# A change to a kernel

A Trainium2 kernel in Tile for eight cores. Each change is traced through the code before it is run; then its result is given, and at the end why.

## The inputs

From the reference program:

~~~python
kernel_name = 'mk_adj_resnorm_d2_adj_r2_614c04'
~~~

The reference program's inputs, by name, type and shape, before any split over the cores:

~~~text
x: bfloat16 [8, 1024, 128]
adj: bfloat16 [1024, 1024]
L0_gnn_Theta1: bfloat16 [640, 128]
L0_gnn_bias: bfloat16 [128]
L1_gnn_W: bfloat16 [128, 128]
L1_gnn_a_src: bfloat16 [128, 1]
L1_gnn_a_dst: bfloat16 [128, 1]
~~~

## The kernel

This version passes the check below.

~~~python
import concourse.bass as bass
import concourse.tile as tile
from concourse import mybir
from concourse.masks import make_identity
F32 = mybir.dt.float32
BF = mybir.dt.bfloat16
ALU = mybir.AluOpType
ACT = mybir.ActivationFunctionType
ENG = mybir.EngineType
P = 128
T = 8
N = 1024
PARTS = [(0, 4), (4, 8)]
def input_shard_spec():
    return {"x": (("core_a", "core_b", "hbm"), None, None)}
def kernel(tc, ins, outs):
    nc = tc.nc
    x, adj = ins["x"], ins["adj"]
    theta, bias = ins["L0_gnn_Theta1"], ins["L0_gnn_bias"]
    W, a_src, a_dst = ins["L1_gnn_W"], ins["L1_gnn_a_src"], ins["L1_gnn_a_dst"]
    out = outs[0]
    mm = nc.tensor.matmul
    with (
        tc.tile_pool(name="c", bufs=1) as c,
        tc.tile_pool(name="w", bufs=3) as wk,
        tc.tile_pool(name="pt", bufs=2, space=bass.MemoryType.PSUM) as pt,
        tc.tile_pool(name="pm", bufs=6, space=bass.MemoryType.PSUM) as pm,
        tc.manual_schedule(engines={ENG.PE, ENG.DVE, ENG.Activation}),
    ):
        xn = c.tile([P, T, P], BF, name="xn")
        nc.sync.dma_start(out=xn[:], in_=x[0].rearrange("(p t) f -> p t f", t=T))
        A = [c.tile([P, N], BF, name=f"A{t}") for t in range(T)]
        adjv = adj[:, :].rearrange("(p t) w -> p t w", t=T)
        for t in range(T):
            nc.sync.dma_start(out=A[t][:], in_=adjv[:, t, :])
        Wt = c.tile([P, P], BF, name="Wt")
        nc.scalar.dma_start(out=Wt[:], in_=W[:, :])
        av = c.tile([P, 2], BF, name="av")
        nc.scalar.dma_start(out=av[:, 0:1], in_=a_src[:, :])
        nc.scalar.dma_start(out=av[:, 1:2], in_=a_dst[:, :])
        th = c.tile([P, 5, P], BF, name="th")
        nc.scalar.dma_start(out=th[:], in_=theta[:, :].rearrange("(k f) o -> f k o", f=P))
        nc.scalar.preload_act_table_set("natural_log_exp_and_others")
        warm = c.tile([P, 512], BF, name="warm")
        nc.vector.memset(warm[:], 0.0)
        brow = c.tile([P, 4, P], BF, name="brow")
        nc.vector.memset(brow[:], 0.0)
        onr = c.tile([P, P], BF, name="onr")
        nc.vector.memset(onr[:], 0.0)
        nc.vector.memset(onr[0:1, :], 1.0)
        eps = c.tile([P, 1], F32, name="eps")
        nc.vector.memset(eps[:], 1e-5)
        ident = c.tile([P, P], BF, name="ident")
        make_identity(nc, ident[:])
        nid = c.tile([P, P], BF, name="nid")
        nc.gpsimd.tensor_scalar(nid[:], ident[:], -1.0, None, ALU.mult)
        cm = c.tile([P, P], BF, name="cm")
        nc.gpsimd.tensor_scalar(cm[:], ident[:], -1.0 / P, None, ALU.add)
        nc.gpsimd.dma_start(out=brow[0:1, :, :], in_=bias[:].unsqueeze(0).unsqueeze(0).to_broadcast([1, 4, P]))
        wps = pm.tile([P, 512], F32, name="wps", tag="m")
        for k in range(6):
            mm(wps[:], lhsT=warm[:, 0:P], rhs=warm[:], start=True, stop=True)
        Wx = c.tile([P, P], BF, name="Wx")
        wp = pt.tile([P, 2, P], F32, name="wp", tag="t")
        mm(wp[:, 0, :], lhsT=cm[:], rhs=Wt[:], start=True, stop=True)
        mm(wp[:, 1, :], lhsT=Wt[:], rhs=cm[:], start=True, stop=True)
        wT = c.tile([P, P], BF, name="wT")
        nc.vector.tensor_copy(wT[:], wp[:, 1, :])
        nc.vector.tensor_copy(Wx[:], wp[:, 0, :])
        wa = c.tile([P, 2], BF, name="wa")
        wa_ps = pt.tile([P, 2], F32, name="wa_ps", tag="t")
        mm(wa_ps[:], lhsT=wT[:], rhs=av[:], start=True, stop=True)
        nc.vector.tensor_copy(wa[:], wa_ps[:])
        t24 = c.tile([P, P], F32, name="t24")
        nc.gpsimd.tensor_add(t24[:], th[:, 2, :], th[:, 4, :])
        thA = c.tile([P, P], BF, name="thA")
        nc.gpsimd.tensor_sub(thA[:], th[:, 0, :], t24[:])
        thB = c.tile([P, P], BF, name="thB")
        nc.gpsimd.tensor_add(thB[:], th[:, 1, :], th[:, 3, :])
        thC = c.tile([P, P], BF, name="thC")
        nc.gpsimd.tensor_scalar(thC[:], t24[:], 2.0, None, ALU.mult)
        xT = c.tile([P, T, P], BF, name="xT")
        x1_ps = [pm.tile([P, 512], F32, name=f"x1_ps{h}", tag="m") for h in range(2)]
        z_ps = [pm.tile([P, 4, P], F32, name=f"z_ps{h}", tag="m") for h in range(2)]
        y_ps = [pm.tile([P, 4, P], F32, name=f"y_ps{h}", tag="m") for h in range(2)]
        mk = [c.tile([P, N], BF, name=f"mk{t}") for t in range(T)]
        mT = c.tile([P, T, T, P], BF, name="mT")
        def strided(tl, t):
            return tl[:].rearrange("p (q s) -> p q s", s=T)[:, :, t]
        def mask_tile(t):
            nc.vector.tensor_scalar(mk[t][:], A[t][:], 0.0, None, ALU.is_gt)
            nc.vector.tensor_tensor(strided(mk[t], t), strided(A[t], t), nid[:], ALU.is_gt)
        def mask_transpose(t):
            m_ps = pt.tile([P, T, P], BF, name="m_ps", tag="t")
            for s in range(T):
                nc.tensor.transpose(m_ps[:, s, :], strided(mk[t], s), ident[:])
            if t in (1, 4, 7):
                nc.vector.tensor_copy(mT[:, :, t, :], m_ps[:])
            else:
                nc.scalar.copy(mT[:, :, t, :], m_ps[:])
        for t in range(T):
            for h in range(2):
                mm(x1_ps[h][:], lhsT=xn[:, t, :], rhs=A[t][:, h * 512:(h + 1) * 512], start=(t == 0), stop=(t == T - 1))
            mask_tile(t)
            if t == 0:
                xT_ps = pt.tile([P, T, P], BF, name="xT_ps", tag="t")
                for k in range(T):
                    nc.tensor.transpose(xT_ps[:, k, :], xn[:, k, :], ident[:])
                nc.scalar.copy(xT[:], xT_ps[:])
            else:
                if t == 5:
                    for h in range(2):
                        mm(z_ps[h][:], lhsT=onr[:], rhs=brow[:], start=True, stop=False, skip_group_check=True)
                        for k in range(4):
                            mm(z_ps[h][:, k, :], lhsT=xT[:, h * 4 + k, :], rhs=thA[:], start=False, stop=False, skip_group_check=True)
                            mm(y_ps[h][:, k, :], lhsT=xT[:, h * 4 + k, :], rhs=thB[:], start=(k == 0), stop=False, skip_group_check=True)
                mask_transpose(t - 1)
        x1 = c.tile([P, T, P], BF, name="x1")
        for h in range(2):
            src = x1_ps[h][:].rearrange("f (p t) -> f t p", t=T)
            dst = x1[:, :, h * 64:(h + 1) * 64]
            if h == 0:
                nc.scalar.copy(dst, src)
            else:
                nc.vector.tensor_copy(dst, src)
        mask_transpose(T - 1)
        y = c.tile([P, T, P], BF, name="y")
        for t in range(T):
            mm(y_ps[t // 4][:, t % 4, :], lhsT=x1[:, t, :], rhs=thC[:], start=False, stop=True, skip_group_check=True)
        nc.scalar.copy(y[:, 0:4, :], y_ps[0][:])
        nc.vector.tensor_copy(y[:, 4:8, :], y_ps[1][:])
        r = c.tile([P, T, P], BF, name="r")
        rT = c.tile([P, T, P], BF, name="rT")
        xp = c.tile([P, T, P], BF, name="xp")
        R = c.tile([P, T, P], BF, name="R")
        hv = c.tile([P, T, P + 1], BF, name="hv")
        q = c.tile([P, T], F32, name="q")
        v = c.tile([P, T], F32, name="v")
        vr = c.tile([P, T], F32, name="vr")
        rs = c.tile([P, T], F32, name="rs")
        nm = c.tile([P, T], F32, name="nm")
        Rc = c.tile([P, T], BF, name="Rc")
        ee = c.tile([P, T, 2], F32, name="ee")
        def hop2(h, s0, s1):
            for s in range(s0, s1):
                for k in range(4):
                    mm(z_ps[h][:, k, :], lhsT=strided(A[s], h * 4 + k), rhs=y[:, s, :], start=False, stop=(s == T - 1), skip_group_check=True)
        def stats(src, nt, rs_ap, nm_ap):
            st = wk.tile([P, nt, 6], F32, name="st", tag="st")
            mv = wk.tile([P, nt, 2], F32, name="mv", tag="mv")
            for k in range(nt):
                nc.vector.bn_stats(st[:, k, :], src(k))
            for k in range(nt):
                nc.vector.bn_aggr(mv[:, k, :], st[:, k, :])
            nc.scalar.activation(rs_ap, mv[:, :, 1], ACT.Ln, bias=eps[:])
            nc.scalar.activation(rs_ap, rs_ap, ACT.Exp, scale=-0.5)
            nc.vector.scalar_tensor_tensor(nm_ap, mv[:, :, 0], -1.0, rs_ap, ALU.mult, ALU.mult)
        def ln1_a(h):
            hs = slice(h * 4, h * 4 + 4)
            nc.vector.scalar_tensor_tensor(r[:, hs, :], z_ps[h][:], 0.0, xn[:, hs, :], ALU.max, ALU.add)
            tp = pt.tile([P, 4, P], BF, name="tp", tag="t")
            for k in range(4):
                nc.tensor.transpose(tp[:, k, :], r[:, h * 4 + k, :], ident[:])
            nc.scalar.copy(rT[:, hs, :], tp[:])
            stats(lambda k: r[:, h * 4 + k, :], 4, rs[:, hs], nm[:, hs])
        def ln1_b(h):
            hs = slice(h * 4, h * 4 + 4)
            e_ps = pt.tile([P, 4, 2], F32, name="e_ps", tag="t")
            for k in range(4):
                mm(e_ps[:, k, :], lhsT=rT[:, h * 4 + k, :], rhs=wa[:], start=True, stop=True)
            nc.vector.tensor_tensor(ee[:, hs, :], e_ps[:], rs[:, hs].unsqueeze(2).to_broadcast([P, 4, 2]), ALU.mult)
            nc.scalar.activation(Rc[:, hs], ee[:, hs, 0], ACT.Exp, scale=0.8)
            nc.scalar.activation(q[:, hs], ee[:, hs, 1], ACT.Exp, scale=-0.8)
            nc.scalar.activation(v[:, hs], ee[:, hs, 1], ACT.Exp)
            R_ps = pm.tile([P, 4, P], F32, name="R_ps", tag="m")
            for k in range(4):
                mm(R_ps[:, k, :], lhsT=Rc[:, h * 4 + k:h * 4 + k + 1].to_broadcast([P, P]), rhs=ident[:], start=True, stop=True)
            h_ps = pm.tile([P, 4, P], F32, name="h_ps", tag="m")
            for k in range(4):
                mm(h_ps[:, k, :], lhsT=rT[:, h * 4 + k, :], rhs=Wx[:], start=True, stop=True)
            nc.scalar.copy(R[:, hs, :], R_ps[:])
            nc.vector.tensor_tensor(vr[:, hs], v[:, hs], rs[:, hs], ALU.mult)
            nc.vector.tensor_copy(hv[:, hs, P:P + 1], v[:, hs].unsqueeze(2))
            for k in range(4):
                t = h * 4 + k
                nc.scalar.activation(hv[:, t, 0:P], h_ps[:, k, :], ACT.Copy, scale=vr[:, t:t + 1])
            for k in range(4):
                t = h * 4 + k
                nc.gpsimd.tensor_scalar(xp[:, t, :], r[:, t, :], rs[:, t:t + 1], nm[:, t:t + 1], ALU.mult, ALU.add)
        hop2(0, 0, 8)
        hop2(1, 0, 4)
        ln1_a(0)
        hop2(1, 4, 8)
        ln1_a(1)
        ln1_b(0)
        ln1_b(1)
        def attend(i0, i1):
            nt = i1 - i0
            nb = (nt + 2) // 3
            at = [pm.tile([P, 3, P + 1], F32, name="at_ps", tag="m") for _ in range(nb)]
            for s in range(T):
                pr = wk.tile([P, nt, P], BF, name="pr", tag="pr")
                nc.vector.tensor_scalar(pr[:], R[:, i0:i1, :], q[:, s:s + 1], None, ALU.max)
                pp = wk.tile([P, nt, P], BF, name="pp", tag="pp")
                nc.vector.tensor_tensor(pp[:], pr[:], mT[:, s, i0:i1, :], ALU.mult)
                for k in range(nt):
                    mm(at[k // 3][:, k % 3, :], lhsT=pp[:, k, :], rhs=hv[:, s, :], start=(s == 0 and k % 3 == 0), stop=(s == T - 1), skip_group_check=True)
            return at
        def epilogue(part, i0, i1, at):
            nt = i1 - i0
            rd = wk.tile([P, nt], F32, name="rd", tag="rd")
            for b in range(len(at)):
                w = min(3, nt - 3 * b)
                nc.vector.reciprocal(rd[:, 3 * b:3 * b + w], at[b][:, 0:w, P])
            E = wk.tile([P, nt, P], BF, name="E", tag="E")
            G = wk.tile([P, nt, P], BF, name="G", tag="G")
            for k in range(nt):
                nc.scalar.activation(E[:, k, :], at[k // 3][:, k % 3, 0:P], ACT.Exp, scale=rd[:, k:k + 1])
                nc.scalar.activation(G[:, k, :], at[k // 3][:, k % 3, 0:P], ACT.Relu, scale=rd[:, k:k + 1])
            nc.vector.tensor_scalar(E[:], E[:], 1.0, None, ALU.min)
            r2 = pm.tile([P, nt, P], F32, name="r2", tag="m")
            mm(r2[:], lhsT=ident[:], rhs=xp[:, i0:i1, :], start=True, stop=False)
            mm(r2[:], lhsT=ident[:], rhs=G[:], start=False, stop=False)
            mm(r2[:], lhsT=ident[:], rhs=E[:], start=False, stop=True)
            rs2 = wk.tile([P, nt], F32, name="rs2", tag="rs2")
            nm2 = wk.tile([P, nt], F32, name="nm2", tag="nm2")
            stats(lambda k: r2[:, k, :], nt, rs2[:], nm2[:])
            ot = c.tile([P, nt, P], BF, name=f"ot{part}")
            for k in range(nt):
                if k % 2 == 0:
                    nc.vector.tensor_scalar(ot[:, k, :], r2[:, k, :], rs2[:, k:k + 1], nm2[:, k:k + 1], ALU.mult, ALU.add)
                else:
                    nc.scalar.activation(ot[:, k, :], r2[:, k, :], ACT.Identity, scale=rs2[:, k:k + 1], bias=nm2[:, k:k + 1])
            every = c.tile([P, 8, nt, P], BF, name=f"every{part}")
            with tc.collective(replica_groups=[list(range(8))], shared_outs=[every[:]], sems=1) as cc:
                (recv,) = cc.sems
                inc = cc.remote_dma_broadcast_einops(every[:], ot[:], remote_sem=recv, repeat="R p t f -> S p R t f")
                cc.wait_inc(recv, inc, acquire=[every[:]])
            ov = out[:, :, :].rearrange("b (p t) f -> p b t f", t=T)
            for b in range(2):
                nc.sync.dma_start(out=ov[:, 4 * b:4 * b + 4, i0:i1, :], in_=every[:, 4 * b:4 * b + 4, :, :])
        ats = []
        for (i0, i1) in PARTS:
            ats.append(attend(i0, i1))
        for part, (i0, i1) in enumerate(PARTS):
            epilogue(part, i0, i1, ats[part])
~~~

## The check

Each version is built for the chip and then run in the instruction-level simulator with its race detector on. The run must end, and the outputs must be finite and agree with the reference within bounds. A version can fail by a data race, a semaphore race, a deadlock, NaN or inf, wrong values, a read of memory that it has not written, or a refusal by the build. The simulator fills memory that was never written with NaN and refuses most reads of bytes that still belong to an earlier tile. Tile gives a tile its slot at its first write; tiles of one tag take their slots in the order in which the code first writes them, while other ready work may be reordered; a deadlock over slots is found when the kernel is built.

## Change 1, to the kernel above

~~~diff
--- before.py
+++ after.py
@@ -10,7 +10,76 @@
 P = 128
 T = 8
 N = 1024
-PARTS = [(0, 4), (4, 8)]
+PARTS = [(0, 3), (3, 6), (6, 8)]
+VERBOSE = True
+ACT_S = [(5, 6, 7), (1, 3, 5, 7), (1, 3, 5, 7)]
+class Plan:
+    LAT = 0.14
+    def __init__(self, banks):
+        self.ops, self.names, self.banks = [], {}, banks
+    def op(self, name, eng, dur, fn, deps=(), uses=(), at=0.0):
+        assert name not in self.names, name
+        alts = {eng: dur} if isinstance(eng, str) else eng
+        self.names[name] = len(self.ops)
+        self.ops.append([name, alts, fn, tuple(deps), tuple(uses), at])
+    def run(self, held, start):
+        ops, names, lat = self.ops, self.names, self.LAT
+        n = len(ops)
+        succ = [[] for _ in ops]
+        for i, o in enumerate(ops):
+            for d in o[3]:
+                succ[names[d]].append(i)
+        prio = [0.0] * n
+        seen, topo = set(), []
+        def visit(i):
+            if i in seen:
+                return
+            seen.add(i)
+            for j in succ[i]:
+                visit(j)
+            topo.append(i)
+        for i in range(n):
+            visit(i)
+        for i in topo:
+            prio[i] = min(ops[i][1].values()) + max([prio[j] + lat for j in succ[i]], default=0.0)
+        users = {}
+        for i, o in enumerate(ops):
+            for k in o[4]:
+                users.setdefault(k, []).append(i)
+        end, when = {}, []
+        free = dict.fromkeys("PAVG", start)
+        live = {k: None for k in held}
+        bank_free = [start] * (self.banks - len(held))
+        left = set(range(n))
+        while left:
+            cand = []
+            for i in left:
+                name, alts, fn, deps, uses, at = ops[i]
+                if any(names[d] not in end for d in deps):
+                    continue
+                t = max([at] + [end[names[d]] + lat for d in deps])
+                need = [k for k in uses if k not in live]
+                if len(need) > len(bank_free):
+                    continue
+                if need:
+                    t = max([t] + sorted(bank_free)[:len(need)])
+                e, f, b = min((max(t, free[e]) + d, e, max(t, free[e])) for e, d in alts.items())
+                cand.append((b, i, e, f))
+            first = min(x[0] for x in cand)
+            b, i, f, e = max((x for x in cand if x[0] <= first + 0.06), key=lambda x: prio[x[1]])
+            name, alts, fn, deps, uses, at = ops[i]
+            for k in uses:
+                if k not in live:
+                    live[k] = None
+                    bank_free.remove(min(bank_free))
+            free[e] = f
+            end[i] = f
+            left.discard(i)
+            when.append((b, len(when), i, e))
+            for k in uses:
+                if all(j in end for j in users[k]):
+                    bank_free.append(max(end[j] for j in users[k]) + lat)
+        return [(b, ops[i][0], ops[i][2], e, end[i]) for b, _, i, e in sorted(when)]
 def input_shard_spec():
     return {"x": (("core_a", "core_b", "hbm"), None, None)}
 def kernel(tc, ins, outs):
@@ -22,13 +91,15 @@
     mm = nc.tensor.matmul
     with (
         tc.tile_pool(name="c", bufs=1) as c,
-        tc.tile_pool(name="w", bufs=3) as wk,
-        tc.tile_pool(name="pt", bufs=2, space=bass.MemoryType.PSUM) as pt,
-        tc.tile_pool(name="pm", bufs=6, space=bass.MemoryType.PSUM) as pm,
-        tc.manual_schedule(engines={ENG.PE, ENG.DVE, ENG.Activation}),
+        tc.tile_pool(name="w", bufs=4) as wk,
+        tc.tile_pool(name="pm", bufs=7, space=bass.MemoryType.PSUM) as pm,
+        tc.tile_pool(name="pd", bufs=1, space=bass.MemoryType.PSUM) as pd,
+        tc.manual_schedule(engines={ENG.PE, ENG.DVE, ENG.Activation, ENG.Pool}),
     ):
         xn = c.tile([P, T, P], BF, name="xn")
         nc.sync.dma_start(out=xn[:], in_=x[0].rearrange("(p t) f -> p t f", t=T))
+        th = c.tile([P, 5, P], BF, name="th")
+        nc.sync.dma_start(out=th[:], in_=theta[:, :].rearrange("(k f) o -> f k o", f=P))
         A = [c.tile([P, N], BF, name=f"A{t}") for t in range(T)]
         adjv = adj[:, :].rearrange("(p t) w -> p t w", t=T)
         for t in range(T):
@@ -38,8 +109,6 @@
         av = c.tile([P, 2], BF, name="av")
         nc.scalar.dma_start(out=av[:, 0:1], in_=a_src[:, :])
         nc.scalar.dma_start(out=av[:, 1:2], in_=a_dst[:, :])
-        th = c.tile([P, 5, P], BF, name="th")
-        nc.scalar.dma_start(out=th[:], in_=theta[:, :].rearrange("(k f) o -> f k o", f=P))
         nc.scalar.preload_act_table_set("natural_log_exp_and_others")
         warm = c.tile([P, 512], BF, name="warm")
         nc.vector.memset(warm[:], 0.0)
@@ -57,181 +126,266 @@
         cm = c.tile([P, P], BF, name="cm")
         nc.gpsimd.tensor_scalar(cm[:], ident[:], -1.0 / P, None, ALU.add)
         nc.gpsimd.dma_start(out=brow[0:1, :, :], in_=bias[:].unsqueeze(0).unsqueeze(0).to_broadcast([1, 4, P]))
-        wps = pm.tile([P, 512], F32, name="wps", tag="m")
-        for k in range(6):
-            mm(wps[:], lhsT=warm[:, 0:P], rhs=warm[:], start=True, stop=True)
-        Wx = c.tile([P, P], BF, name="Wx")
-        wp = pt.tile([P, 2, P], F32, name="wp", tag="t")
-        mm(wp[:, 0, :], lhsT=cm[:], rhs=Wt[:], start=True, stop=True)
-        mm(wp[:, 1, :], lhsT=Wt[:], rhs=cm[:], start=True, stop=True)
-        wT = c.tile([P, P], BF, name="wT")
-        nc.vector.tensor_copy(wT[:], wp[:, 1, :])
-        nc.vector.tensor_copy(Wx[:], wp[:, 0, :])
-        wa = c.tile([P, 2], BF, name="wa")
-        wa_ps = pt.tile([P, 2], F32, name="wa_ps", tag="t")
-        mm(wa_ps[:], lhsT=wT[:], rhs=av[:], start=True, stop=True)
-        nc.vector.tensor_copy(wa[:], wa_ps[:])
+        def keep_warm(n):
+            wps = pd.tile([P, 512], F32, name="wps", tag="d")
+            for _ in range(n):
+                mm(wps[:], lhsT=warm[:, 0:P], rhs=warm[:], start=True, stop=True)
+        keep_warm(5)
         t24 = c.tile([P, P], F32, name="t24")
-        nc.gpsimd.tensor_add(t24[:], th[:, 2, :], th[:, 4, :])
         thA = c.tile([P, P], BF, name="thA")
-        nc.gpsimd.tensor_sub(thA[:], th[:, 0, :], t24[:])
         thB = c.tile([P, P], BF, name="thB")
+        thC = c.tile([P, P], BF, name="thC")
         nc.gpsimd.tensor_add(thB[:], th[:, 1, :], th[:, 3, :])
-        thC = c.tile([P, P], BF, name="thC")
-        nc.gpsimd.tensor_scalar(thC[:], t24[:], 2.0, None, ALU.mult)
         xT = c.tile([P, T, P], BF, name="xT")
-        x1_ps = [pm.tile([P, 512], F32, name=f"x1_ps{h}", tag="m") for h in range(2)]
-        z_ps = [pm.tile([P, 4, P], F32, name=f"z_ps{h}", tag="m") for h in range(2)]
-        y_ps = [pm.tile([P, 4, P], F32, name=f"y_ps{h}", tag="m") for h in range(2)]
+        u = c.tile([P, T, P], BF, name="u")
+        y = c.tile([P, T, P], BF, name="y")
         mk = [c.tile([P, N], BF, name=f"mk{t}") for t in range(T)]
         mT = c.tile([P, T, T, P], BF, name="mT")
+        ps = {}
+        def bank(key, shape, dt=F32):
+            ps[key] = pm.tile(shape, dt, name=key, tag="m")
+            return ps[key]
         def strided(tl, t):
             return tl[:].rearrange("p (q s) -> p q s", s=T)[:, :, t]
-        def mask_tile(t):
-            nc.vector.tensor_scalar(mk[t][:], A[t][:], 0.0, None, ALU.is_gt)
-            nc.vector.tensor_tensor(strided(mk[t], t), strided(A[t], t), nid[:], ALU.is_gt)
-        def mask_transpose(t):
-            m_ps = pt.tile([P, T, P], BF, name="m_ps", tag="t")
-            for s in range(T):
-                nc.tensor.transpose(m_ps[:, s, :], strided(mk[t], s), ident[:])
-            if t in (1, 4, 7):
-                nc.vector.tensor_copy(mT[:, :, t, :], m_ps[:])
-            else:
-                nc.scalar.copy(mT[:, :, t, :], m_ps[:])
-        for t in range(T):
-            for h in range(2):
-                mm(x1_ps[h][:], lhsT=xn[:, t, :], rhs=A[t][:, h * 512:(h + 1) * 512], start=(t == 0), stop=(t == T - 1))
-            mask_tile(t)
-            if t == 0:
-                xT_ps = pt.tile([P, T, P], BF, name="xT_ps", tag="t")
-                for k in range(T):
-                    nc.tensor.transpose(xT_ps[:, k, :], xn[:, k, :], ident[:])
-                nc.scalar.copy(xT[:], xT_ps[:])
-            else:
-                if t == 5:
-                    for h in range(2):
-                        mm(z_ps[h][:], lhsT=onr[:], rhs=brow[:], start=True, stop=False, skip_group_check=True)
-                        for k in range(4):
-                            mm(z_ps[h][:, k, :], lhsT=xT[:, h * 4 + k, :], rhs=thA[:], start=False, stop=False, skip_group_check=True)
-                            mm(y_ps[h][:, k, :], lhsT=xT[:, h * 4 + k, :], rhs=thB[:], start=(k == 0), stop=False, skip_group_check=True)
-                mask_transpose(t - 1)
-        x1 = c.tile([P, T, P], BF, name="x1")
-        for h in range(2):
-            src = x1_ps[h][:].rearrange("f (p t) -> f t p", t=T)
-            dst = x1[:, :, h * 64:(h + 1) * 64]
-            if h == 0:
+        def half(h):
+            return slice(h * 4, h * 4 + 4)
+        def copy(e, dst, src):
+            if e == "A":
                 nc.scalar.copy(dst, src)
             else:
                 nc.vector.tensor_copy(dst, src)
-        mask_transpose(T - 1)
-        y = c.tile([P, T, P], BF, name="y")
-        for t in range(T):
-            mm(y_ps[t // 4][:, t % 4, :], lhsT=x1[:, t, :], rhs=thC[:], start=False, stop=True, skip_group_check=True)
-        nc.scalar.copy(y[:, 0:4, :], y_ps[0][:])
-        nc.vector.tensor_copy(y[:, 4:8, :], y_ps[1][:])
+        for h in range(2):
+            xt = bank(f"xT{h}", [P, 4, P], BF)
+            for k in range(4):
+                nc.tensor.transpose(xt[:, k, :], xn[:, h * 4 + k, :], ident[:])
+            copy("AV"[h], xT[:, half(h), :], xt[:])
+        nc.vector.tensor_add(t24[:], th[:, 2, :], th[:, 4, :])
+        nc.vector.tensor_scalar(thC[:], t24[:], 2.0, None, ALU.mult)
+        nc.gpsimd.tensor_sub(thA[:], th[:, 0, :], t24[:])
+        Wx = c.tile([P, P], BF, name="Wx")
+        wT = c.tile([P, P], BF, name="wT")
+        wa = c.tile([P, 2], BF, name="wa")
+        wp = bank("wp", [P, 2, P])
+        keep_warm(1)
+        mm(wp[:, 0, :], lhsT=cm[:], rhs=Wt[:], start=True, stop=True)
+        mm(wp[:, 1, :], lhsT=Wt[:], rhs=cm[:], start=True, stop=True)
+        keep_warm(1)
+        for h in range(2):
+            up = bank(f"u{h}", [P, 4, P])
+            for k in range(4):
+                mm(up[:, k, :], lhsT=xT[:, h * 4 + k, :], rhs=thC[:], start=(k == 0), stop=True, skip_group_check=True)
+            copy("AV"[h], u[:, half(h), :], up[:])
+        nc.scalar.copy(wT[:], wp[:, 1, :])
+        nc.scalar.copy(Wx[:], wp[:, 0, :])
+        for h in range(2):
+            yp = bank(f"y{h}", [P, 4, P])
+            for k in range(4):
+                mm(yp[:, k, :], lhsT=xT[:, h * 4 + k, :], rhs=thB[:], start=(k == 0), stop=False, skip_group_check=True)
+        for h in range(2):
+            zp = bank(f"z{h}", [P, 4, P])
+            mm(zp[:], lhsT=onr[:], rhs=brow[:], start=True, stop=False, skip_group_check=True)
         r = c.tile([P, T, P], BF, name="r")
         rT = c.tile([P, T, P], BF, name="rT")
         xp = c.tile([P, T, P], BF, name="xp")
         R = c.tile([P, T, P], BF, name="R")
+        dR = c.tile([P, T, P], BF, name="dR")
         hv = c.tile([P, T, P + 1], BF, name="hv")
+        chv = c.tile([P, T, P + 1], BF, name="chv")
         q = c.tile([P, T], F32, name="q")
         v = c.tile([P, T], F32, name="v")
         vr = c.tile([P, T], F32, name="vr")
+        cq = c.tile([P, T], F32, name="cq")
+        nb = c.tile([P, T], F32, name="nb")
         rs = c.tile([P, T], F32, name="rs")
-        nm = c.tile([P, T], F32, name="nm")
         Rc = c.tile([P, T], BF, name="Rc")
+        Rf = c.tile([P, T], F32, name="Rf")
         ee = c.tile([P, T, 2], F32, name="ee")
-        def hop2(h, s0, s1):
-            for s in range(s0, s1):
-                for k in range(4):
-                    mm(z_ps[h][:, k, :], lhsT=strided(A[s], h * 4 + k), rhs=y[:, s, :], start=False, stop=(s == T - 1), skip_group_check=True)
-        def stats(src, nt, rs_ap, nm_ap):
+        plan = Plan(7)
+        op = plan.op
+        MM = 0.06
+        def hop(dst, rhs, h, s):
+            for k in range(4):
+                mm(ps[f"{dst}{h}"][:, k, :], lhsT=strided(A[s], h * 4 + k), rhs=rhs[:, s, :], start=False, stop=(s == T - 1), skip_group_check=True)
+        def mask_gt(t):
+            nc.vector.tensor_scalar(mk[t][:], A[t][:], 0.0, None, ALU.is_gt)
+        def mask_diag(t):
+            nc.vector.tensor_tensor(strided(mk[t], t), strided(A[t], t), nid[:], ALU.is_gt)
+        def mask_tr(t, g):
+            mp = bank(f"m{t}{g}", [P, 4, P], BF)
+            for k in range(4):
+                nc.tensor.transpose(mp[:, k, :], strided(mk[t], g * 4 + k), ident[:])
+        def mask_ev(e, t, g):
+            copy(e, mT[:, half(g), t, :], ps[f"m{t}{g}"][:])
+        def zinit(h):
+            for k in range(4):
+                mm(ps[f"z{h}"][:, k, :], lhsT=xT[:, h * 4 + k, :], rhs=thA[:], start=False, stop=False, skip_group_check=True)
+        def wa_mm():
+            mm(bank("wa", [P, 2])[:], lhsT=wT[:], rhs=av[:], start=True, stop=True)
+        for s in range(T):
+            arr = 13.35 + 0.794 * s
+            for h in range(2):
+                op(f"hop1_{h}{s}", "P", 4 * MM, lambda e, h=h, s=s: hop("y", u, h, s), [f"hop1_{h}{s - 1}"] if s else [], [f"y{h}"], at=arr)
+            op(f"mg{s}", "V", 0.335, lambda e, s=s: mask_gt(s), at=arr)
+            op(f"md{s}", "V", 0.2, lambda e, s=s: mask_diag(s), [f"mg{s}"])
+            for g in range(2):
+                op(f"mt{s}{g}", "P", 4 * MM, lambda e, s=s, g=g: mask_tr(s, g), [f"md{s}"], [f"m{s}{g}"])
+                op(f"mT{s}{g}", {"A": 0.478, "V": 0.331}, None, lambda e, s=s, g=g: mask_ev(e, s, g), [f"mt{s}{g}"], [f"m{s}{g}"])
+        op("wa", "P", 0.05, lambda e: wa_mm(), [], ["wa"], at=15.0)
+        op("wac", "V", 0.07, lambda e: nc.vector.tensor_copy(wa[:], ps["wa"][:]), ["wa"], ["wa"])
+        for h in range(2):
+            op(f"zi{h}", "P", 4 * MM, lambda e, h=h: zinit(h), [], [f"z{h}"], at=14.5)
+            op(f"yv{h}", {"A": 0.478, "V": 0.598}, None, lambda e, h=h: copy(e, y[:, half(h), :], ps[f"y{h}"][:]), [f"hop1_{h}7"], [f"y{h}"])
+            for s in range(T):
+                op(f"hop2_{h}{s}", "P", 4 * MM, lambda e, h=h, s=s: hop("z", y, h, s), [f"yv{s // 4}", f"hop2_{h}{s - 1}" if s else f"zi{h}"], [f"z{h}"])
+        def stats(src, nt):
             st = wk.tile([P, nt, 6], F32, name="st", tag="st")
             mv = wk.tile([P, nt, 2], F32, name="mv", tag="mv")
             for k in range(nt):
                 nc.vector.bn_stats(st[:, k, :], src(k))
             for k in range(nt):
                 nc.vector.bn_aggr(mv[:, k, :], st[:, k, :])
-            nc.scalar.activation(rs_ap, mv[:, :, 1], ACT.Ln, bias=eps[:])
-            nc.scalar.activation(rs_ap, rs_ap, ACT.Exp, scale=-0.5)
-            nc.vector.scalar_tensor_tensor(nm_ap, mv[:, :, 0], -1.0, rs_ap, ALU.mult, ALU.mult)
-        def ln1_a(h):
-            hs = slice(h * 4, h * 4 + 4)
-            nc.vector.scalar_tensor_tensor(r[:, hs, :], z_ps[h][:], 0.0, xn[:, hs, :], ALU.max, ALU.add)
-            tp = pt.tile([P, 4, P], BF, name="tp", tag="t")
+            return mv
+        def rstd(dst, mv):
+            nc.scalar.activation(dst, mv[:, :, 1], ACT.Ln, bias=eps[:])
+            nc.scalar.activation(dst, dst, ACT.Exp, scale=-0.5)
+        mvs = {}
+        def f_r(h):
+            nc.vector.scalar_tensor_tensor(r[:, half(h), :], ps[f"z{h}"][:], 0.0, xn[:, half(h), :], ALU.max, ALU.add)
+        def f_t(h):
+            tp = bank(f"tp{h}", [P, 4, P], BF)
             for k in range(4):
                 nc.tensor.transpose(tp[:, k, :], r[:, h * 4 + k, :], ident[:])
-            nc.scalar.copy(rT[:, hs, :], tp[:])
-            stats(lambda k: r[:, h * 4 + k, :], 4, rs[:, hs], nm[:, hs])
-        def ln1_b(h):
-            hs = slice(h * 4, h * 4 + 4)
-            e_ps = pt.tile([P, 4, 2], F32, name="e_ps", tag="t")
-            for k in range(4):
-                mm(e_ps[:, k, :], lhsT=rT[:, h * 4 + k, :], rhs=wa[:], start=True, stop=True)
-            nc.vector.tensor_tensor(ee[:, hs, :], e_ps[:], rs[:, hs].unsqueeze(2).to_broadcast([P, 4, 2]), ALU.mult)
-            nc.scalar.activation(Rc[:, hs], ee[:, hs, 0], ACT.Exp, scale=0.8)
-            nc.scalar.activation(q[:, hs], ee[:, hs, 1], ACT.Exp, scale=-0.8)
-            nc.scalar.activation(v[:, hs], ee[:, hs, 1], ACT.Exp)
-            R_ps = pm.tile([P, 4, P], F32, name="R_ps", tag="m")
-            for k in range(4):
-                mm(R_ps[:, k, :], lhsT=Rc[:, h * 4 + k:h * 4 + k + 1].to_broadcast([P, P]), rhs=ident[:], start=True, stop=True)
-            h_ps = pm.tile([P, 4, P], F32, name="h_ps", tag="m")
-            for k in range(4):
-                mm(h_ps[:, k, :], lhsT=rT[:, h * 4 + k, :], rhs=Wx[:], start=True, stop=True)
-            nc.scalar.copy(R[:, hs, :], R_ps[:])
-            nc.vector.tensor_tensor(vr[:, hs], v[:, hs], rs[:, hs], ALU.mult)
-            nc.vector.tensor_copy(hv[:, hs, P:P + 1], v[:, hs].unsqueeze(2))
-            for k in range(4):
-                t = h * 4 + k
-                nc.scalar.activation(hv[:, t, 0:P], h_ps[:, k, :], ACT.Copy, scale=vr[:, t:t + 1])
-            for k in range(4):
-                t = h * 4 + k
-                nc.gpsimd.tensor_scalar(xp[:, t, :], r[:, t, :], rs[:, t:t + 1], nm[:, t:t + 1], ALU.mult, ALU.add)
-        hop2(0, 0, 8)
-        hop2(1, 0, 4)
-        ln1_a(0)
-        hop2(1, 4, 8)
-        ln1_a(1)
-        ln1_b(0)
-        ln1_b(1)
-        def attend(i0, i1):
+        def f_st(h):
+            mvs[h] = stats(lambda k: r[:, h * 4 + k, :], 4)
+        def f_e(h):
+            ep = bank(f"e{h}", [P, 4, 2])
+            for k in range(4):
+                mm(ep[:, k, :], lhsT=rT[:, h * 4 + k, :], rhs=wa[:], start=True, stop=True)
+        def f_h(h):
+            hp = bank(f"h{h}", [P, 4, P])
+            for k in range(4):
+                mm(hp[:, k, :], lhsT=rT[:, h * 4 + k, :], rhs=Wx[:], start=True, stop=True)
+        def f_ee(h):
+            nc.vector.tensor_tensor(ee[:, half(h), :], ps[f"e{h}"][:], rs[:, half(h)].unsqueeze(2).to_broadcast([P, 4, 2]), ALU.mult)
+        def f_R(h):
+            rp = bank(f"R{h}", [P, 4, P])
+            for k in range(4):
+                mm(rp[:, k, :], lhsT=Rc[:, h * 4 + k:h * 4 + k + 1].to_broadcast([P, P]), rhs=ident[:], start=True, stop=True)
+        def f_rec(h):
+            with nc.allow_low_precision(reason="bf16 matmul operand"):
+                nc.vector.reciprocal(hv[:, half(h), P:P + 1], rs[:, half(h)].unsqueeze(2))
+        for h in range(2):
+            hs = half(h)
+            op(f"r{h}", "V", 0.602, lambda e, h=h: f_r(h), [f"hop2_{h}7"], [f"z{h}"])
+            op(f"t{h}", "P", 4 * MM, lambda e, h=h: f_t(h), [f"r{h}"], [f"tp{h}"])
+            op(f"rT{h}", {"A": 0.478, "V": 0.331}, None, lambda e, h=h: copy(e, rT[:, half(h), :], ps[f"tp{h}"][:]), [f"t{h}"], [f"tp{h}"])
+            op(f"st{h}", "V", 1.1, lambda e, h=h: f_st(h), [f"r{h}"])
+            op(f"ln{h}", "A", 0.45, lambda e, h=h: rstd(rs[:, half(h)], mvs[h]), [f"st{h}"])
+            op(f"e{h}", "P", 0.1, lambda e, h=h: f_e(h), [f"rT{h}", "wac"], [f"e{h}"])
+            op(f"h{h}", "P", 4 * MM, lambda e, h=h: f_h(h), [f"rT{h}"], [f"h{h}"])
+            op(f"ee{h}", "V", 0.077, lambda e, h=h: f_ee(h), [f"ln{h}", f"e{h}"], [f"e{h}"])
+            op(f"xR{h}", "A", 0.097, lambda e, hs=hs: nc.scalar.activation(Rc[:, hs], ee[:, hs, 0], ACT.Exp, scale=0.8), [f"ee{h}"])
+            op(f"xv{h}", "A", 0.097, lambda e, hs=hs: nc.scalar.activation(v[:, hs], ee[:, hs, 1], ACT.Exp), [f"ee{h}"])
+            op(f"xq{h}", "A", 0.097, lambda e, hs=hs: nc.scalar.activation(q[:, hs], ee[:, hs, 1], ACT.Exp, scale=-0.8), [f"ee{h}"])
+            op(f"Rb{h}", "P", 4 * MM, lambda e, h=h: f_R(h), [f"xR{h}"], [f"R{h}"])
+            op(f"Rv{h}", {"A": 0.478, "V": 0.598}, None, lambda e, h=h: copy(e, R[:, half(h), :], ps[f"R{h}"][:]), [f"Rb{h}"], [f"R{h}"])
+            op(f"hv{h}", {"A": 0.478, "V": 0.598}, None, lambda e, h=h: copy(e, hv[:, half(h), 0:P], ps[f"h{h}"][:]), [f"h{h}"], [f"h{h}"])
+            op(f"rec{h}", "V", 0.094, lambda e, h=h: f_rec(h), [f"ln{h}"])
+            op(f"vr{h}", "V", 0.073, lambda e, hs=hs: nc.vector.tensor_tensor(vr[:, hs], v[:, hs], rs[:, hs], ALU.mult), [f"xv{h}"])
+            op(f"rf{h}", "V", 0.071, lambda e, hs=hs: nc.vector.tensor_copy(Rf[:, hs], Rc[:, hs]), [f"xR{h}"])
+            op(f"cq{h}", "V", 0.073, lambda e, hs=hs: nc.vector.tensor_tensor(cq[:, hs], q[:, hs], vr[:, hs], ALU.mult), [f"xq{h}", f"vr{h}"])
+            op(f"nb{h}", "V", 0.071, lambda e, hs=hs: nc.vector.tensor_scalar(nb[:, hs], cq[:, hs], -1.0, None, ALU.mult), [f"cq{h}"])
+        for t in range(T):
+            h = t // 4
+            if any(t in a for a in ACT_S):
+                op(f"c{t}", "G", 0.577, lambda e, t=t: nc.gpsimd.tensor_scalar(chv[:, t, :], hv[:, t, :], cq[:, t:t + 1], None, ALU.mult), [f"cq{h}", f"hv{h}", f"rec{h}"])
+            op(f"d{t}", "V", 0.163, lambda e, t=t: nc.vector.tensor_scalar(dR[:, t, :], ident[:], Rf[:, t:t + 1], None, ALU.mult), [f"rf{h}"])
+            op(f"x{t}", "G", 0.574, lambda e, t=t: nc.gpsimd.tensor_scalar(xp[:, t, :], r[:, t, :], rs[:, t:t + 1], None, ALU.mult), [f"ln{h}"])
+        tmp = {}
+        count = {}
+        def attn(p, lt, rhs, total):
+            i0, i1 = PARTS[p]
+            n = count.get(p, 0)
+            if n == 0:
+                bank(f"at{p}", [P, 3, P + 1])
+            count[p] = n + 1
+            for k in range(i1 - i0):
+                mm(ps[f"at{p}"][:, k, :], lhsT=lt(k), rhs=rhs, start=(n == 0 and k == 0), stop=(n == total - 1), skip_group_check=True)
+        def f_max(p, s):
+            i0, i1 = PARTS[p]
+            pr = tmp["pr", p, s] = wk.tile([P, i1 - i0, P], BF, name="pr", tag="pr")
+            nc.vector.tensor_scalar(pr[:], R[:, i0:i1, :], q[:, s:s + 1], vr[:, s:s + 1], ALU.max, ALU.mult)
+        def f_mul(p, s):
+            i0, i1 = PARTS[p]
+            pp = tmp["pp", p, s] = wk.tile([P, i1 - i0, P], BF, name="pp", tag="pp")
+            nc.vector.tensor_tensor(pp[:], tmp["pr", p, s][:], mT[:, s, i0:i1, :], ALU.mult)
+        def f_cR(p, s):
+            i0, i1 = PARTS[p]
+            cp = bank(f"c{p}{s}", [P, i1 - i0, P])
+            for k in range(i1 - i0):
+                mm(cp[:, k, :], lhsT=strided(mk[i0 + k], s), rhs=dR[:, i0 + k, :], start=True, stop=True)
+        def f_ca(p, s):
+            i0, i1 = PARTS[p]
+            pp = tmp["pp", p, s] = wk.tile([P, i1 - i0, P], BF, name="pa", tag="pa")
+            nc.scalar.activation(pp[:], ps[f"c{p}{s}"][:], ACT.Relu, scale=vr[:, s:s + 1], bias=nb[:, s:s + 1])
+        def f_g(p):
+            i0, i1 = PARTS[p]
             nt = i1 - i0
-            nb = (nt + 2) // 3
-            at = [pm.tile([P, 3, P + 1], F32, name="at_ps", tag="m") for _ in range(nb)]
-            for s in range(T):
-                pr = wk.tile([P, nt, P], BF, name="pr", tag="pr")
-                nc.vector.tensor_scalar(pr[:], R[:, i0:i1, :], q[:, s:s + 1], None, ALU.max)
-                pp = wk.tile([P, nt, P], BF, name="pp", tag="pp")
-                nc.vector.tensor_tensor(pp[:], pr[:], mT[:, s, i0:i1, :], ALU.mult)
-                for k in range(nt):
-                    mm(at[k // 3][:, k % 3, :], lhsT=pp[:, k, :], rhs=hv[:, s, :], start=(s == 0 and k % 3 == 0), stop=(s == T - 1), skip_group_check=True)
-            return at
-        def epilogue(part, i0, i1, at):
-            nt = i1 - i0
+            at = ps[f"at{p}"]
             rd = wk.tile([P, nt], F32, name="rd", tag="rd")
-            for b in range(len(at)):
-                w = min(3, nt - 3 * b)
-                nc.vector.reciprocal(rd[:, 3 * b:3 * b + w], at[b][:, 0:w, P])
-            E = wk.tile([P, nt, P], BF, name="E", tag="E")
-            G = wk.tile([P, nt, P], BF, name="G", tag="G")
-            for k in range(nt):
-                nc.scalar.activation(E[:, k, :], at[k // 3][:, k % 3, 0:P], ACT.Exp, scale=rd[:, k:k + 1])
-                nc.scalar.activation(G[:, k, :], at[k // 3][:, k % 3, 0:P], ACT.Relu, scale=rd[:, k:k + 1])
+            nc.vector.reciprocal(rd[:], at[:, 0:nt, P])
+            g = tmp["g", p] = wk.tile([P, nt, P], BF, name="g", tag="g")
+            nc.vector.tensor_tensor(g[:], at[:, 0:nt, 0:P], rd[:].unsqueeze(2).to_broadcast([P, nt, P]), ALU.mult)
+        def f_E(p):
+            i0, i1 = PARTS[p]
+            E = tmp["E", p] = wk.tile([P, i1 - i0, P], BF, name="E", tag="E")
+            nc.scalar.activation(E[:], tmp["g", p][:], ACT.Exp)
+        def f_G(p):
+            i0, i1 = PARTS[p]
+            G = tmp["G", p] = wk.tile([P, i1 - i0, P], BF, name="G", tag="G")
+            nc.vector.tensor_scalar(G[:], tmp["g", p][:], 0.0, None, ALU.max)
+        def f_m(p):
+            E = tmp["E", p]
             nc.vector.tensor_scalar(E[:], E[:], 1.0, None, ALU.min)
-            r2 = pm.tile([P, nt, P], F32, name="r2", tag="m")
-            mm(r2[:], lhsT=ident[:], rhs=xp[:, i0:i1, :], start=True, stop=False)
-            mm(r2[:], lhsT=ident[:], rhs=G[:], start=False, stop=False)
-            mm(r2[:], lhsT=ident[:], rhs=E[:], start=False, stop=True)
-            rs2 = wk.tile([P, nt], F32, name="rs2", tag="rs2")
-            nm2 = wk.tile([P, nt], F32, name="nm2", tag="nm2")
-            stats(lambda k: r2[:, k, :], nt, rs2[:], nm2[:])
-            ot = c.tile([P, nt, P], BF, name=f"ot{part}")
-            for k in range(nt):
-                if k % 2 == 0:
-                    nc.vector.tensor_scalar(ot[:, k, :], r2[:, k, :], rs2[:, k:k + 1], nm2[:, k:k + 1], ALU.mult, ALU.add)
+        def cut(p):
+            i0, i1 = PARTS[p]
+            na = (i1 - i0 + 1) // 2
+            return ((0, na), (na, i1 - i0))
+        def f_r2a(p):
+            i0, i1 = PARTS[p]
+            for b, (k0, k1) in enumerate(cut(p)):
+                r2 = bank(f"r2{p}{b}", [P, k1 - k0, P])
+                mm(r2[:], lhsT=ident[:], rhs=xp[:, i0 + k0:i0 + k1, :], start=True, stop=False)
+                mm(r2[:], lhsT=ident[:], rhs=tmp["G", p][:, k0:k1, :], start=False, stop=False)
+        def f_r2b(p):
+            for b, (k0, k1) in enumerate(cut(p)):
+                mm(ps[f"r2{p}{b}"][:], lhsT=ident[:], rhs=tmp["E", p][:, k0:k1, :], start=False, stop=True)
+        def r2_at(p, k):
+            b = 0 if k < cut(p)[0][1] else 1
+            return ps[f"r2{p}{b}"][:, k - cut(p)[b][0], :]
+        def f_st2(p):
+            i0, i1 = PARTS[p]
+            tmp["mv", p] = stats(lambda k: r2_at(p, k), i1 - i0)
+        def f_ln2(p):
+            i0, i1 = PARTS[p]
+            tmp["rs", p] = wk.tile([P, i1 - i0], F32, name="rs2", tag="rs2")
+            rstd(tmp["rs", p][:], tmp["mv", p])
+        def f_nm(p):
+            i0, i1 = PARTS[p]
+            tmp["nm", p] = wk.tile([P, i1 - i0], F32, name="nm2", tag="nm2")
+            nc.vector.scalar_tensor_tensor(tmp["nm", p][:], tmp["mv", p][:, :, 0], -1.0, tmp["rs", p][:], ALU.mult, ALU.mult)
+            tmp["ot", p] = c.tile([P, i1 - i0, P], BF, name=f"ot{p}")
+        def f_ot(e, p, b):
+            ot, rs2, nm2 = tmp["ot", p], tmp["rs", p], tmp["nm", p]
+            for k in range(*cut(p)[b]):
+                if e == "A":
+                    nc.scalar.activation(ot[:, k, :], r2_at(p, k), ACT.Identity, scale=rs2[:, k:k + 1], bias=nm2[:, k:k + 1])
                 else:
-                    nc.scalar.activation(ot[:, k, :], r2[:, k, :], ACT.Identity, scale=rs2[:, k:k + 1], bias=nm2[:, k:k + 1])
-            every = c.tile([P, 8, nt, P], BF, name=f"every{part}")
+                    nc.vector.tensor_scalar(ot[:, k, :], r2_at(p, k), rs2[:, k:k + 1], nm2[:, k:k + 1], ALU.mult, ALU.add)
+        def f_send(p):
+            i0, i1 = PARTS[p]
+            ot = tmp["ot", p]
+            every = c.tile([P, 8, i1 - i0, P], BF, name=f"every{p}")
             with tc.collective(replica_groups=[list(range(8))], shared_outs=[every[:]], sems=1) as cc:
                 (recv,) = cc.sems
                 inc = cc.remote_dma_broadcast_einops(every[:], ot[:], remote_sem=recv, repeat="R p t f -> S p R t f")
@@ -239,8 +393,47 @@
             ov = out[:, :, :].rearrange("b (p t) f -> p b t f", t=T)
             for b in range(2):
                 nc.sync.dma_start(out=ov[:, 4 * b:4 * b + 4, i0:i1, :], in_=every[:, 4 * b:4 * b + 4, :, :])
-        ats = []
-        for (i0, i1) in PARTS:
-            ats.append(attend(i0, i1))
-        for part, (i0, i1) in enumerate(PARTS):
-            epilogue(part, i0, i1, ats[part])
+        for p, (i0, i1) in enumerate(PARTS):
+            nt = i1 - i0
+            w = nt * P
+            act = ACT_S[p]
+            total = T + len(act)
+            hs_i = sorted({t // 4 for t in range(i0, i1)})
+            adds = []
+            for s in range(T):
+                h, g = s // 4, s // 4
+                mts = [f"mT{t}{g}" for t in range(i0, i1)]
+                if s in act:
+                    op(f"cR{p}{s}", "P", nt * MM, lambda e, p=p, s=s: f_cR(p, s), [f"d{t}" for t in range(i0, i1)] + [f"md{t}" for t in range(i0, i1)], [f"c{p}{s}"])
+                    op(f"ca{p}{s}", "A", 0.24 + w * 0.00083, lambda e, p=p, s=s: f_ca(p, s), [f"cR{p}{s}", f"nb{h}"], [f"c{p}{s}"])
+                    op(f"at{p}{s}", "P", nt * MM, lambda e, p=p, s=s, n=total: attn(p, lambda k: tmp["pp", p, s][:, k, :], hv[:, s, :], n), [f"ca{p}{s}", f"hv{h}", f"rec{h}"], [f"at{p}"])
+                    op(f"co{p}{s}", "P", nt * MM, lambda e, p=p, s=s, i0=i0, n=total: attn(p, lambda k: mT[:, s, i0 + k, :], chv[:, s, :], n), [f"c{s}"] + mts, [f"at{p}"])
+                    adds += [f"at{p}{s}", f"co{p}{s}"]
+                else:
+                    op(f"mx{p}{s}", "V", 0.19 + w * 0.00026, lambda e, p=p, s=s: f_max(p, s), [f"Rv{x}" for x in hs_i] + [f"vr{h}", f"xq{h}"])
+                    op(f"ml{p}{s}", "V", 0.07 + w * 0.00052, lambda e, p=p, s=s: f_mul(p, s), [f"mx{p}{s}"] + mts)
+                    op(f"at{p}{s}", "P", nt * MM, lambda e, p=p, s=s, n=total: attn(p, lambda k: tmp["pp", p, s][:, k, :], hv[:, s, :], n), [f"ml{p}{s}", f"hv{h}", f"rec{h}"], [f"at{p}"])
+                    adds.append(f"at{p}{s}")
+            r2k = [f"r2{p}0", f"r2{p}1"]
+            op(f"g{p}", "V", 0.28 + w * 0.00098, lambda e, p=p: f_g(p), adds, [f"at{p}"])
+            op(f"E{p}", "A", 0.095 + w * 0.00083, lambda e, p=p: f_E(p), [f"g{p}"])
+            op(f"G{p}", "V", 0.067 + w * 0.00026, lambda e, p=p: f_G(p), [f"g{p}"])
+            op(f"m{p}", "V", 0.067 + w * 0.00026, lambda e, p=p: f_m(p), [f"E{p}"])
+            op(f"r2a{p}", "P", 4 * nt * MM / 2, lambda e, p=p: f_r2a(p), [f"G{p}"] + [f"x{t}" for t in range(i0, i1)], r2k)
+            op(f"r2b{p}", "P", nt * MM, lambda e, p=p: f_r2b(p), [f"m{p}", f"r2a{p}"], r2k)
+            op(f"st2{p}", "V", 0.275 * nt, lambda e, p=p: f_st2(p), [f"r2b{p}"], r2k)
+            op(f"ln2{p}", "A", 0.45, lambda e, p=p: f_ln2(p), [f"st2{p}"])
+            op(f"nm{p}", "V", 0.07, lambda e, p=p: f_nm(p), [f"ln2{p}"])
+            for b in range(2):
+                n = cut(p)[b][1] - cut(p)[b][0]
+                op(f"ot{p}{b}", {"A": 0.344 * n, "V": 0.319 * n}, None, lambda e, p=p, b=b: f_ot(e, p, b), [f"nm{p}"], [r2k[b]])
+            op(f"send{p}", "G", 0.9, lambda e, p=p: f_send(p), [f"ot{p}0", f"ot{p}1"])
+        busy = 14.9
+        for b, name, fn, e, end in plan.run(["y0", "y1", "z0", "z1"], 14.9):
+            if e == "P":
+                if b - busy > 0.6:
+                    keep_warm(int((b - busy - 0.2) / 0.3))
+                busy = end
+            fn(e)
+            if VERBOSE:
+                print(f"{b:8.2f} {end:8.2f} {e} {name}")
~~~

### Trace

1. Hunks in order.
 - `PARTS` becomes three parts of 3, 3 and 2 tiles. `Plan`, a list scheduler, and `ACT_S` are new.
 - Pools: `w` goes from 3 to 4 bufs; PSUM becomes `pm` with 7 banks and `pd` with 1. `ENG.Pool` joins `manual_schedule`.
 - `th` loads from the sync queue.
 - Preamble: `keep_warm`, `xT`, `wp`, `u = x thC`, then `y0,y1,z0,z1` are opened.
 - Two hops, masks, first norm and the two head halves become `op(...)` entries.
 - Attention is split into a DVE path (`mx`, `ml`, tags `pr`, `pp`) and a PE/ACT path (`cR`, `ca`, tag `pa`, plus `co` with `chv`).
 - Epilogue: `g`, `E`, `G`, two `r2` banks, `send`.
 - At the end the plan is run and each `fn` is called in order of planned start.

2. First-hop algebra. Before, `y = xT thB + (A x) thC`. Now `u` holds `x thC`, and `hop("y", u, h, s)` adds `strided(A[s], h*4+k)` against `u[:, s, :]`. The sum runs over rows 8p+s for output column 8q+t, the same product reassociated. The opening `start=(k == 0)` clears the bank's bits; k = 1..3 then overwrite disjoint columns, as the Trainium skill on PSUM describes for groups sharing a bank. Closed.

3. Attention algebra. DVE path: `max(R, q)*vr*mT` against `hv`, whose last column is 1/rs. As vr = v*rs, the numerator is v*rs*h and the denominator v. Agrees.
 ACT path: `cR` gives mask*R, and `Relu(vr*c - q*vr)` gives vr*max(R-q,0) where the mask is 1, and 0 elsewhere. `co` adds mask*q*vr*hv. The sum is mask*vr*max(R,q)*hv. Agrees. `chv` is written for t in {1,3,5,6,7}, which covers every `s in act`.

4. `xp` loses `nm`. The dropped term is constant along a row, and the second norm subtracts the row mean. Closed.

5. PSUM banks. 7 + 1 = 8. `at` takes 3*129*4 = 1548 bytes, one bank; four fp32 tiles of 128 fill 2048 bytes. The plan holds `y0,y1,z0,z1` and hands out three more; a key's bank returns only after all its users end, plus `lat`. Emission is sorted by start, so at most seven banks are live at any point in the order. Could the `c0` banks starve the second half? z1, c05, c06, c07 and at0 make five, leaving two for `tp1`, `e1`, `h1`. `h1` is freed by `hv1` without needing `nb1`. No starvation shows.

6. Does the plan count SBUF slots? `uses` lists only PSUM keys such as `[f"at{p}"]`. The `mx` entry has no `uses`:
 `op(f"mx{p}{s}", "V", 0.19 + w * 0.00026, ... [f"Rv{x}" for x in hs_i] + [f"vr{h}", f"xq{h}"])`.
 Its body writes a new tile `wk.tile(..., name="pr", tag="pr")`, from a pool of `bufs=4`. The only reader is `ml`, also on "V". DVE is in `manual_schedule`, so its order is the emission order. If five `mx` come before the first of their `ml`, the fifth waits for a slot that only a later instruction of its own queue frees.

7. Does the plan emit `mx` in runs? Priority is `min(dur) + max(prio[succ] + lat)`. For w = 384, `mx` is about 0.29 and `ml` about 0.27, so prio(mx) = 0.29 + 0.14 + prio(ml). Parts 0 and 1 have the same width and tail, so every `ml` of these parts has the same priority, and every ready `mx` of them outranks every ready `ml`. Also, an `ml` is ready only 0.14 after its `mx`, beyond the 0.06 window. So while an `mx` of part 0 or 1 is ready, no `ml` is taken.

8. How many are ready together? Part 0 has `mx` for s = 0..4 (5, 6, 7 are in `act`); part 1 for s = 0, 2, 4, 6. After `Rv0`, `vr0`, `xq0`, the four `mx00..mx03` are ready at once and take all four slots. A fifth comes if `mx04` (needs `vr1`, `xq1`) or a part 1 `mx` (needs `Rv1`) is ready before these are drained.

9. Distance between the halves. hop2_0 and hop2_1 have equal priority tails, so after one step of h=0 the matching step of h=1 ranks higher; they alternate and end about 0.24 apart. `r1` outranks `st0`, so `r0, r1, st0, st1` follow on DVE and half 1 trails by about 1.1. Let T0 and T1 be the ends of `xR0`, `xR1`. `Rb0` ends near T0+0.38 and `Rv0` near T0+1.0, so `mx00` is ready near T0+1.14.
 From T1+0.24 DVE also receives `rf1`, `vr1`, `cq1`, `nb1` and `d4..d7`. The `d` entries feed `cR`, `ca`, `at`: 0.16 + 0.14 + 0.18 + 0.14 + 0.56 + 0.14 above prio(at), about 1.3, against about 0.84 for `mx`. Those for part 1 go first. DVE then reaches about T1+1.5 with at most one or two `mx` done. By then `Rv1` (near T1+1.0) is done, so `mx02, mx03, mx04, mx10, mx12, mx14, mx16` are all ready and all outrank `ml00`. About nine `mx` precede the first `ml`.

10. Does a slower half 1 rescue it? Suppose `ml00..ml03` drain first. Then `mx04` and the four `mx` of part 1 still compete; `d4`, `d5` and the small operations push `mx04` to about when `Rv1` ends, which gives a run of five. Only if `ml04` slips in before `Rv1` does the run stay at four. These times are hand estimates, so this is strong but not certain.

11. The rest. `pp` and `pa` are freed by PE, in a different queue, and `at` follows each in the plan. `mv` holds at most two or three tiles. `pd` is rewritten only by PE. `wa`, `Wx`, `rec`, `vr` are each a dependency of their readers, directly or through `nb`. `every{p}` is separate for each part. The GpSimd operations (`chv`, `xp`, `thA`) touch only SBUF, as the Trainium skill on PSUM requires. No earlier fault shows.

12. Ranking. The strongest finding is the slot cycle on `pr`: four slots, writer and only reader both on DVE in fixed order, and a plan that prefers every `mx` of parts 0 and 1 to their `ml`. It is met when the build allocates slots, before any value is computed. What could spare it is an error in the estimated times. The forecast is a deadlock over slots found by the build.

Verdict before the run: it deadlocks (chance of passing: 21 in 100).

### Result

The version deadlocked.

~~~text
concourse.bass_interp.DeadlockException: Deadlock detected!
Tile pr_628 (needed by I-629, InstTensorScalarPtr from kernel.py::317) is waiting for a slot of tag 'pr' (without tag= or offset=, a tile's tag is its name) of pool 'w' (bufs=4); all of that tag's slots are held by pr_602, pr_611, pr_617, pr_626.
Tile pa_653 (needed by I-654, InstActivation from kernel.py::330) is waiting for a slot of tag 'pa' (without tag= or offset=, a tile's tag is its name) of pool 'w' (bufs=4); all of that tag's slots are held by pa_604, pa_619, pa_630, pa_641.
If the tiles on a line above must be live at the same time, raise bufs= for their tag or give some of them another tag.
Core 0, ins I-638, InstTensorScalarPtr from kernel.py::317 deadlocked waiting for instruction I-629, InstTensorScalarPtr from kernel.py::317 to start in instruction I-638
Core 0, ins I-640, InstTensorScalarPtr from kernel.py::317 deadlocked waiting for instruction I-638, InstTensorScalarPtr from kernel.py::317 to start in instruction I-640
Core 0, ins I-662, InstTensorTensor from kernel.py::321 deadlocked waiting for instruction I-652, InstTensorScalarPtr from kernel.py::317 to start in instruction I-662
Core 0, ins I-664, InstTensorTensor from kernel.py::321 deadlocked waiting for instruction I-662, InstTensorTensor from kernel.py::321 to start in instruction I-664
Core 0, ins I-666, InstActivation from kernel.py::330 deadlocked waiting for instruction I-654, InstActivation from kernel.py::330 to start in instruction I-666
Core 0, ins I-668, InstMatmult from kernel.py::313 deadlocked waiting for instruction I-662, InstTensorTensor from kernel.py::321 to complete in instruction I-668
Core 0, ins I-669, InstMatmult from kernel.py::313 deadlocked waiting for instruction I-662, InstTensorTensor from kernel.py::321 to complete in instruction I-669
Core 0, ins I-669, InstMatmult from kernel.py:
~~~

## Trying a fix

Steps 6 to 9 found this fault: I-629, the fifth `pr` write, needs a slot held by pr_602, pr_611, pr_617, pr_626, whose readers follow on DVE. The `pa_653` line likely follows from it through PE. `PARTS` and `ACT_S` imply 13 `pr`, 13 `pp`, 11 `pa`: `bufs=13` covers all.

~~~diff
--- before.py
+++ after.py
@@ -92,5 +92,5 @@
     with (
         tc.tile_pool(name="c", bufs=1) as c,
-        tc.tile_pool(name="w", bufs=4) as wk,
+        tc.tile_pool(name="w", bufs=13) as wk,
         tc.tile_pool(name="pm", bufs=7, space=bass.MemoryType.PSUM) as pm,
         tc.tile_pool(name="pd", bufs=1, space=bass.MemoryType.PSUM) as pd,
~~~

No tag of `w` has more than 13 tiles, so none waits for a slot. The large tags take 6 x 768 bytes, about 60 to 68 KiB over 13 slots; with about 95 KiB in `c` this stays below the usable 208 KiB. PSUM order is kept by the plan's bank count. The remaining risk is a race or wrong value that the deadlock hid, such as a missing dependency among the `op` entries; a recount of them found none. Chance of passing: 85 in 100.

The patched version passed the check.

The pass confirms that enough `w` slots cure the stall; the patched version was not run on a chip. It adds no order and keeps the whole change, at the price of SBUF. `pr`, `pp` and `pa` were raised together, so whether `pp` and `pa` needed it too is unproven. "The fifth `pr` write" is likely, not shown: the message shows only four slots held. `Plan` still counts no SBUF slots; `uses` is the other place to mend.

## Why change 1 failed

A write that waits for a slot must not stand ahead, on its own in-order queue, of the read that frees one. That follows from `bufs`, from `manual_schedule` and from a `Plan` whose `uses` name only PSUM banks. As many slots as tiles remove the reuse, so no such wait is left. Before the change, `attend` emitted each `pp` straight after its `pr`.

On a chip. The build stops while the instructions are being ordered, so no program exists and nothing reaches a chip.

The trace in hindsight. The forecast was right, by the reported cause. Steps 6 and 7 decided it.

Step 11 has one false claim: "`wa`, `Wx`, `rec`, `vr` are each a dependency of their readers". `h{h}` lists only `rT{h}`; `Wx` is instead copied before the plan is run. The same step closed `pa` because it is "freed by PE, in a different queue". That is true, but too little: the `pa` write waits for a slot while the PE queue waits on a stalled `ml`.

Step 9's timings, which are estimates, gave about nine `mx` in a row. The message names eight `pr` (four holders, I-629, I-638, I-640, I-652) and is likely one unbroken run, though it does not show what stands between I-640 and I-652. Step 10's doubt, whether the run stays at four, is settled: a further `pr` write met four held slots.

To carry over. When a list scheduler fixes an engine's order, check that it accounts for SBUF tag slots as well as PSUM banks: count how many tiles of one tag, freed by a read on the same queue, its priorities can leave written and not yet freed at any point in the order, and compare with `bufs`. Check tags freed from another queue too, since that queue may be waiting on the stalled one.
